# A change to a kernel

A Trainium2 kernel in raw Bass. Each change is traced through the code before it is run; then its result is given, and at the end why.

## The inputs

The reference program's inputs, by name, type and shape:

~~~text
x: float32 [64, 128, 128]
ctx_1024: float32 [64, 120, 128]
mask_BxS2_bf1: bool [64, 120]
L0_attn_in_proj_w: float32 [4640, 128]
L0_attn_z_bias: float32 [256]
L0_attn_conv_w: float32 [4352, 4]
L0_attn_conv_b: float32 [4352]
L0_attn_D: float32 [32]
L0_attn_out_proj_w: float32 [128, 256]
L0_xattn_Wq: float32 [128, 128]
L0_xattn_bq: float32 [128]
L0_xattn_Wk: float32 [128, 128]
L0_xattn_bk: float32 [128]
L0_xattn_Wv: float32 [128, 128]
L0_xattn_bv: float32 [128]
L0_xattn_Wo: float32 [128, 128]
L0_xattn_bo: float32 [128]
L0_ffn_Wg: float32 [8, 128]
L0_ffn_W1: float32 [8, 256, 128]
L0_ffn_b1: float32 [8, 256]
L0_ffn_W2: float32 [8, 256, 128]
L0_ffn_b2: float32 [8, 256]
L0_ffn_W3: float32 [8, 128, 256]
L0_ffn_b3: float32 [8, 128]
L1_attn_Wq: float32 [128, 128]
L1_attn_Wk: float32 [128, 128]
L1_attn_Wv: float32 [128, 128]
L1_xattn_qkv_w: float32 [384, 128]
L1_xattn_qkv_b: float32 [384]
L1_xattn_sa_out_w: float32 [128, 128]
L1_xattn_sa_out_b: float32 [128]
L1_xattn_in_proj_w: float32 [384, 128]
L1_xattn_in_proj_b: float32 [384]
L1_xattn_mha_out_w: float32 [128, 128]
L1_xattn_mha_out_b: float32 [128]
L1_xattn_lin1_w: float32 [512, 128]
L1_xattn_lin1_b: float32 [512]
L1_xattn_lin2_w: float32 [128, 512]
L1_xattn_lin2_b: float32 [128]
L1_xattn_ln1_g: float32 [128]
L1_xattn_ln1_b: float32 [128]
L1_xattn_ln2_g: float32 [128]
L1_xattn_ln2_b: float32 [128]
L1_xattn_ln3_g: float32 [128]
L1_xattn_ln3_b: float32 [128]
L1_ffn_ew: float32 [6, 3]
L1_ffn_act_w: float32 [6]
L1_ffn_We: float32 [20, 128, 128]
L1_ffn_be: float32 [20, 128]
L1_ffn_Wq: float32 [6, 128, 128]
L1_ffn_Wk: float32 [6, 128, 128]
L1_ffn_Wv: float32 [6, 128, 128]
L1_ffn_Wo: float32 [6, 128, 128]
L1_ffn_ln_g: float32 [128]
L1_ffn_ln_b: float32 [128]
~~~

## The kernel

This version passes the check below. Parts that the changes do not touch are left out, as marked.

~~~python
from contextlib import ExitStack
import numpy as np
import concourse.bass as bass
from concourse import mybir
F32 = mybir.dt.float32
BF16 = mybir.dt.bfloat16
U8 = mybir.dt.uint8
U32 = mybir.dt.uint32
ALU = mybir.AluOpType
ACT = mybir.ActivationFunctionType
AX = mybir.AxisListType.X
P = 128
BATCH, TOK, CTX, DM = 64, 128, 120, 128
SLOTS = 4
TRIPS = BATCH // SLOTS
M_HEADS, M_STATE, M_INNER, TAPS = 32, 64, 256, 4
M_XBC = M_INNER + 2 * M_HEADS * M_STATE
M_BC_TILES = (M_XBC - M_INNER) // P
M_C0 = M_BC_TILES // 2
M_PD = M_INNER // M_HEADS
M_STEPS = M_HEADS // 8
CONV_JOBS = 1 + M_BC_TILES // 4
EXPERTS, DFF = 8, 256
FT = DFF // P
NODES, MAX_PREV, EDGES = 6, 5, 20
FF_TILES = 4
NEG_BIG = -1.0e30
WIDE0, WIDE1 = 128, 128
RING = 6
def cell_plan():
    plan, lind = [], 0
    for c in range(NODES):
        n = min(c + 1, MAX_PREV)
        src = c - n
        plan.append(dict(eq=lind + n - 1, ek=lind, ev=lind + n // 2, q=c, k=src + 1, v=src + n // 2 + 1))
        lind += n
    return plan
CELL = cell_plan()
class Attention:
    def __init__(self, n, heads, keys, causal=False, cell=None):
        self.n, self.heads, self.keys, self.causal, self.cell = n, heads, keys, causal, cell
        self.dh = DM // heads
        self.quads = heads // 4
        self.scale = float(1.0 / np.sqrt(np.float32(self.dh)))
CROSS0 = Attention(0, 16, CTX)
SELF1 = Attention(1, 16, TOK, causal=True)
CROSS1 = Attention(2, 8, CTX)
CELLS = [Attention(3 + c, 8, TOK, cell=c) for c in range(NODES)]
ATTENTIONS = [CROSS0, SELF1, CROSS1] + CELLS
MISC = {}
MISC_COLS = 0
# ... lines 52 to 56 left out
ROWS = {}
ROW_COLS = 0
# ... lines 59 to 64 left out
COLS = {}
COL_COLS = 0
# ... lines 67 to 70 left out
SHAPE = {}
SHAPE_COLS = 0
# ... lines 73 to 75 left out
def chain():
    def attention(a):
        if a.cell is not None:
            yield ("edges", a, 1)
        yield ("qkv", a, 1)
        yield ("scores", a, 1)
        yield ("turn_p", a, 1)
        yield ("pv", a, 1)
        if a is not SELF1:
            yield ("turn_o", a, 1)
            yield ("project", a, 1)
    def normed(name):
        yield ("norm", name, 1)
        yield ("turn_x", name, 1)
    yield ("dt", None, 1)
    yield ("z", None, 1)
    yield ("conv", 1, 9)
    yield ("conv", 2, 9)
    yield ("conv_silu", 1, 3)
    yield ("conv", 0, 3)
    yield ("cum", None, 6)
    yield ("conv_silu", 2, 4)
    yield ("conv", 3, 9)
    yield ("conv_silu", 0, 4)
    for c in range(4, CONV_JOBS):
        yield ("conv", c, 9)
        yield ("conv_silu", c - 1, 3)
    yield ("conv_silu", CONV_JOBS - 1, 2)
    yield ("turn_xs", None, 5)
    yield ("ssd", 0, 2)
    for t in range(1, M_STEPS):
        yield ("ssd", t, 9)
        yield ("ssd_out", t - 1, 3 if t > 1 else 2)
    yield ("ssd_out", M_STEPS - 1, 2)
    yield ("gated", None, 1)
    yield ("turn_y", None, 1)
    yield ("mixer_out", None, 1)
# ... lines 113 to 116 left out
    for c in range(EXPERTS * FT // 4):
        yield ("experts_up", c, 1)
    yield ("turn_comb", None, 1)
    yield ("experts_down", None, 1)
    yield from normed("x3")
    yield from attention(SELF1)
    yield from normed("x4")
    yield ("own_values", None, 1)
# ... lines 125 to 135 left out
    yield ("turn_node", None, 1)
    yield ("norm", "node", 1)
    yield ("add_x5", None, 1)
    yield ("norm", "x6", 1)
def engine_times(kind, what):
    residual = ("dve", 0.42, 1.06), ("pool", 1.22, 0.74)
    if kind == "scores":
        if what.quads == 4:
            return ("pool", 0, 3.4), ("pe", 3.6, 3.4), ("dve", 1.1, 4.7), ("act", 2.2, 3.4)
        return ("pool", 0, 1.8), ("pe", 2.05, 1.7), ("dve", 1.05, 2.4), ("act", 2.2, 1.1)
    if kind == "turn_p":
        if what.quads == 4:
            return ("pe", 0, 1.7), (("dve", 1.0, 5.3) if what.causal else ("act", 0.95, 1.9))
        return ("pe", 0, 0.87), ("act", 1.05, 0.96)
    if kind == "pv":
        return (("pe", 0, 0.4), ("dve", 0.6, 1.36), ("pool", 1.5, 0.74)) if what is SELF1 else (("pe", 0, 0.25), ("dve", 0.45, 0.45))
    if kind == "qkv":
        return ("pe", 0, 0.64), (("dve", 0.85, 0.71) if what in (CROSS0, CROSS1) else ("act", 0.85, 0.42))
    if kind == "edges":
        return ("pe", 0, 0.43 * len(what.sources) if hasattr(what, "sources") else 0.8), ("act", 0.85, 1.03)
    if kind == "project":
        return (("pe", 0, 0.43), ("dve", 0.62, 0.26)) if what.cell is not None else (("pe", 0, 0.22), *residual)
    if kind == "norm":
        return (("dve", 0, 0.26),) + ((("pool", 0.45, 0.94),) if what in ("xa", "xb", "xc", "node") else ())
    if kind == "conv":
        return ((("pe", 0, 0.43), ("act", 0.65, 0.69), ("dve", 0.9, 1.56)) if what == 0 else
                (("pe", 0, 0.87), ("act", 1.1, 1.38), ("dve", 1.6, 3.12)))
    if kind == "conv_silu":
        return ("act", 0, 0.52), ("pool", 0.7, 1.5 if what == 0 else 2.55)
    return {
        "dt": (("pe", 0, 1.0), ("act", 1.2, 1.75), ("dve", 2.0, 0.17)),
        "z": (("act", 0, 0.53), ("pool", 0.7, 1.48)),
        "cum": (("pe", 0, 0.25), ("dve", 0.45, 1.64)),
        "turn_xs": (("pe", 0, 0.22), ("act", 0.42, 0.26)),
        "ssd": (("pe", 0, 4.6), ("act", 1.06, 1.5), ("dve", 3.4, 1.2)),
        "ssd_out": (("pe", 0, 0.21),),
        "gated": (("dve", 0, 1.26),),
        "turn_y": (("pe", 0, 0.22), ("act", 0.42, 0.26)),
        "mixer_out": (("pe", 0, 0.6), ("dve", 0.8, 0.73), ("pool", 0.9, 1.26)),
        "turn_x": (("pe", 0, 0.11), ("act", 0.3, 0.16)),
        "turn_o": (("pe", 0, 0.11), ("act", 0.3, 0.16)),
        "gate": (("pe", 0, 0.05), ("dve", 0.42, 0.75)),
        "experts_up": (("pe", 0, 1.71), ("act", 1.07, 1.68), ("pool", 2.4, 2.55), ("dve", 2.75, 1.1)),
        "turn_comb": (("pe", 0, 0.11), ("act", 0.3, 0.16)),
        "experts_down": (("pe", 0, 3.7), ("dve", 2.04, 3.71), ("pool", 4.8, 0.74)),
        "own_values": (("pe", 0, 0.22), ("act", 0.42, 0.25)),
        "own_out": (("pe", 0, 0.22), *residual),
        "lin1": (("pe", 0, 0.87), ("act", 1.2, 1.0)),
        "lin2": (("pe", 0, 0.87), ("dve", 1.16, 1.06), ("pool", 1.22, 0.74)),
        "add_x4": (("dve", 0, 0.73), ("pool", 0.9, 0.74)),
        "turn_node": (("pe", 0, 0.11), ("dve", 0.36, 0.73), ("pool", 0.9, 0.74)),
        "add_x5": (("dve", 0, 0.73), ("pool", 0.9, 0.74)),
    }[kind]
def psum_jobs(kind, what, s):
    if kind == "conv":
        yield (kind, s, what)
    elif kind == "ssd":
        for name in ("decay", "bc"):
            for odd in range(2):
                yield (name, what, s, odd)
    elif kind in ("dt", "cum", "turn_xs", "turn_y", "mixer_out", "gate", "turn_comb", "own_values", "own_out", "lin1", "lin2",
                "turn_node"):
        yield (kind, s)
    elif kind == "turn_x":
        yield (kind, what, s)
    elif kind in ("edges", "qkv", "turn_o", "project"):
        yield (kind, what.n, s)
    elif kind in ("scores", "turn_p"):
        for j in range(what.quads):
            yield (kind, what.n, s, j)
    elif kind == "experts_up":
        yield ("up_g", s, what)
        yield ("up_v", s, what)
    elif kind == "experts_down":
        yield ("down_b", s)
        yield ("down", s, 0)
        yield ("down", s, 1)
HOP = 0.2
NEAR = 0.3
def schedule():
    items = list(chain())
    cost = [sum(t for _, _, t in engine_times(*i[:2])) for i in items]
    left = [sum(cost[k:]) for k in range(len(items) + 1)]
    free = dict(pe=0.0, act=0.0, dve=0.0, pool=0.0)
    ends = [[] for _ in range(SLOTS)]
    released = [0.0] * RING
    silus, blocks, sums, pvs = [0.0, 0.0], [0.0, 0.0], [0.0, 0.0], [0.0]
    unread = {}
    turns = 0
    def times(s):
        kind, what, lag = items[len(ends[s])]
        at = ends[s][-lag] + HOP if len(ends[s]) >= lag else 0.0
        out = []
        for engine, gap, t in engine_times(kind, what):
            at = max(at + gap, free[engine])
            if engine == "pe" and kind not in ("ssd_out", "pv"):
                at = max(at, released[-RING])
            if engine == "act" and kind in ("conv_silu", "experts_up"):
                at = max(at, silus[-2])
            if kind == "scores" and engine == "pool":
                at = max(at, blocks[-2])
            if kind == "ssd" and engine == "dve":
                at = max(at, sums[-2])
            if kind == "pv" and engine == "pe":
                at = max(at, pvs[-1])
            out.append((engine, at, at + t))
        return out
    while any(len(e) < len(items) for e in ends):
        late = [s for s in unread if len(released) - unread[s] >= RING - 1]
        choices = []
        for s in late or range(SLOTS):
            k = len(ends[s])
            if k < len(items) and (items[k][:2] != ("ssd", 0) or turns == s):
                choices.append((times(s)[0][1], -left[k], s))
        soonest = min(choices)[0]
        _, _, s = min((c for c in choices if c[0] <= soonest + NEAR), key=lambda c: c[1:])
        kind, what, _ = items[len(ends[s])]
        held = times(s)
        for engine, _, end in held:
            free[engine] = end
        end = max(t for _, _, t in held)
        if kind == "dt":
            unread[s] = len(released)
        if kind == "z":
            del unread[s]
        released += [end] * len(list(psum_jobs(kind, what, s)))
        if kind in ("conv_silu", "experts_up"):
            silus.append(held[-1 if kind == "conv_silu" else 2][2])
        if kind == "scores":
            blocks.append(held[1][2])
        if kind == "ssd_out":
            sums.append(end)
        if kind == "pv":
            pvs.append(held[1][2])
        ends[s].append(end)
        turns += kind == "gated"
        yield kind, what, s
SCHEDULE = list(schedule())
def order_of(*kinds):
    return {item: i for i, item in enumerate(x for x in SCHEDULE if x[0] in kinds)}
SCORES, PV, CONV, SSD = order_of("scores"), order_of("pv"), order_of("conv"), order_of("ssd")
SILU = order_of("conv_silu", "experts_up")
JOBS = [job for item in SCHEDULE for job in psum_jobs(*item)]
TURN = {job: (i % RING, i // RING + 1) for i, job in enumerate(JOBS)}
def build_decoder(nc, d, out):
    slots = range(SLOTS)
    ctx = ExitStack()
    with ctx:
        def sb(name, shape, dt=F32):
            return ctx.enter_context(nc.sbuf_tensor(name, shape, dt))
        def sem(name):
            return ctx.enter_context(nc.semaphore(name))
        in_w = sb("in_w", [P, M_XBC + M_INNER + M_HEADS])
        up_w = sb("up_w", [P, 2, EXPERTS * DFF])
        down_w = sb("down_w", [P, FT, EXPERTS, DM])
        edge_w = sb("edge_w", [P, EDGES, DM])
        cell_qk_w = sb("cell_qk_w", [P, 2, NODES, P])
        cell_vo_w = sb("cell_vo_w", [P, 2, NODES, DM])
# ... lines 294 to 335 left out
        def w(name):
            o, n = MISC[name]
            return misc_w[:, o:o + n]
        def row(name):
            o, n = ROWS[name]
            return rows[:, o:o + n]
        def col(name, i=0):
            o, n = COLS[name]
            return cols[:, o + i:o + i + 1]
        def colset(name):
            o, n = COLS[name]
            return cols[:, o:o + n]
        def const(name):
            o, n = SHAPE[name]
            return shape_c[:, o:o + n]
        ident = const("ident")
        ones_row = const("tri")[0:1, :]
        def tile(s, i, n=1):
            return big[:, s, i, :] if n == 1 else big[:, s, i:i + n, :]
        def x_T(s):
            return tile(s, 0)
        def attn_T(s, a):
            return tile(s, 1) if a.cell is None else tile(s, 15)
        def attn_N(s, a):
            return tile(s, 4) if a.cell is None else tile(s, 14)
        def edge_T(s, i):
            return tile(s, 7 + i)
        def queries_T(s):
            return tile(s, 11)
        def keys_T(s):
            return tile(s, 12)
        def probs(s, j):
            return tile(s, 16 + 4 * j, 4)
        def values(s, a):
            o = 0 if a.heads == 16 else 144
            return head_values[:, s, o:o + a.heads * (a.dh + 1)].rearrange("p (h c) -> p h c", h=a.heads)
# ... lines 372 to 380 left out
        bank = [ctx.enter_context(nc.psum_tensor(f"bank{i}", [P, 512], F32)) for i in range(RING)]
        acc = [ctx.enter_context(nc.psum_tensor(f"acc{i}", [P, 512], F32)) for i in range(2)]
# ... lines 383 to 419 left out
        WEIGHT_LOADS = 16 * 12
        block = ctx.enter_context(nc.Block())
        def arrived(eng, job):
            b, n = TURN[job]
            eng.wait_ge(bank_full[b], n)
            return bank[b]
        def read_out(ins, job):
            ins.then_inc(bank_read[TURN[job][0]], 1)
        def wait_read(eng, job):
            b, n = TURN[job]
            eng.wait_ge(bank_read[b], n)
        def end_trip(eng, name):
            eng.drain().then_inc(engines_done, 1)
            eng.wait_ge(go[name], 1)
            eng.nop().then_inc(go[name], -1)
        def conv_tiles(c):
            return range(2) if c == 0 else range(4 * c - 2, 4 * c + 2)
        def conv_result(s, c):
            if c == 0:
                return xs_N[:, s, :].rearrange("p (t c) -> p t c", t=2)
            return big[:, s, 4 * c - 4:4 * c, :]
        LN = {"x1": 0, "x2": 1, "x3": 2, "x4": 3, "xa": 4, "xb": 5, "xc": 6, "x5": 7, "node": 8, "x6": 9}
        AFFINE = {"xa": ("g1", "b1", 0), "xb": ("g2", "b2", 1), "xc": ("g3", "b3", 2), "node": ("gc", "bc", 3)}
        def exps_before(a):
            return sum(b.quads for b in ATTENTIONS[:a.n])
        @block.sync
        def _(sync):
            def load_x(i):
                sync.dma_start(x_in_T[:], d["x_T"][i]).then_inc(x_loaded, 16)
            def load_ctx(i):
                sync.dma_start(ctx_T[:], d["ctx_T"][i]).then_inc(ctx_loaded, 16)
                sync.dma_start(mask_u8[:], d["mask"][i].partition_broadcast(P)).then_inc(ctx_loaded, 16)
# ... lines 452 to 460 left out
            def store_and_clear(i):
                for s in slots:
                    sync.wait_ge(x_norm[s], LN["x6"] + 1)
                sync.dma_start(out[i], y[:]).then_inc(stored, 16)
                sync.wait_ge(stored, 16)
                sync.wait_ge(engines_done, 4)
                sync.sem_clear(trip_sems)
                sync.nop().then_inc(stored, -16)
                sync.nop().then_inc(res_loaded, -16)
# ... lines 470 to 487 left out
        def _(pe):
            order = iter(JOBS)
            def claim(job):
                assert next(order) == job, job
                b, n = TURN[job]
                if n > 1:
                    pe.wait_ge(bank_read[b], n - 1)
                for _ in range(17 if job == JOBS[0] else 0):
                    mm(bank[b][:], ident_h[:], causal_h[:, :].unsqueeze(1).to_broadcast([P, 4, P]))
                return bank[b]
            def filled(ins, job):
                ins.then_inc(bank_full[TURN[job][0]], 1)
            def mm(o, lhsT, rhs, start=True, stop=True):
                return pe.matmul(o, lhsT, rhs, start=start, stop=stop, skip_group_check=True)
            pe.wait_ge(weights_in, WEIGHT_LOADS)
            pe.wait_ge(dve_init, 1)
            pe.wait_ge(pool_init, 1)
            with pe.Fori(0, TRIPS):
                pe.wait_ge(x_loaded, 16)
                def projections(s):
                    b = claim(("dt", s))
                    mm(b[:, 0:M_INNER + M_HEADS], x_in_T[:, s, :], in_w[:, M_XBC:], stop=False)
                    filled(mm(b[:, 0:M_INNER], ones_row, row("z_bias")[0:1, :], start=False), ("dt", s))
                def conv_input(s, c):
                    job = ("conv", s, c)
                    b = claim(job)
                    for t, ch in enumerate(conv_tiles(c)):
                        ins = mm(b[:, t * P:(t + 1) * P], in_w[:, ch * P:(ch + 1) * P], x_in_T[:, s, :])
                    filled(ins, job)
                def running_sums(s):
                    b = claim(("cum", s))
                    pe.wait_ge(dt_ready[s], 1)
                    filled(mm(b[0:96, 0:TOK], dt3[:, s].rearrange("p a h -> p (a h)"), const("tri")), ("cum", s))
                def turn_xs(s):
                    b = claim(("turn_xs", s))
                    pe.wait_ge(silu_done, SILU[("conv_silu", 0, s)] + 1)
                    for c in range(2):
                        ins = pe.transpose(b[:, c * P:(c + 1) * P], xs_N[:, s, c * P:(c + 1) * P], ident)
                    filled(ins, ("turn_xs", s))
                def ssd_products(s, t):
                    if t == 0:
                        wait_read(pe, ("cum", s))
                    for odd in range(2):
# ... lines 531 to 533 left out
                        h0 = 8 * t + odd
                        heads = onehot_h[0:96, h0:h0 + 7:2]
                        mm(b[:], cum3[:, s, :], heads.unsqueeze(2).to_broadcast([96, 4, P]), start=False, stop=False)
                        for m in range(4):
                            h = h0 + 2 * m
# ... lines 539 to 542 left out
                    if t == 0:
                        pe.wait_ge(silu_done, SILU[("conv_silu", CONV_JOBS - 1, s)] + 1)
                    for m in range(4):
                        for odd in range(2):
# ... lines 547 to 549 left out
                            if m == 3:
                                filled(ins, ("bc", t, s, odd))
                def ssd_outputs(s, t):
                    u = SSD[("ssd", t, s)]
                    if t == 0:
                        wait_read(pe, ("turn_xs", s))
                        if s > 0:
                            pe.wait_ge(gated_ready[s - 1], 1)
                    for odd in range(2):
                        wait_read(pe, ("bc", t, s, odd))
                    for h in range(8 * t, 8 * t + 8):
                        heads = slice(h * M_PD, min(h * M_PD + WIDE0, M_INNER))
                        ins = mm(acc[0][:, heads], ring_l[:, 2 * (u % 2) + h % 2, h % 8 // 2 * P:(h % 8 // 2 + 1) * P],
                                 xs_N[:, s, heads])
                    ins.then_inc(ssd_read, 1)
                for kind, what, s in SCHEDULE:
                    if kind in ("edges", "qkv", "scores", "turn_p", "pv", "turn_o", "project"):
                        a, n = what, what.n
                    if kind == "dt":
                        projections(s)
                    elif kind == "conv":
                        conv_input(s, what)
                    elif kind == "cum":
                        running_sums(s)
                    elif kind == "turn_xs":
                        turn_xs(s)
                    elif kind == "ssd":
                        ssd_products(s, what)
                    elif kind == "ssd_out":
                        ssd_outputs(s, what)
                    elif kind == "turn_y":
# ... lines 581 to 592 left out
                    elif kind == "turn_x":
                        b = claim((kind, what, s))
                        if what in AFFINE:
                            pe.wait_ge(affine_done[s], AFFINE[what][2] + 1)
                        else:
                            pe.wait_ge(x_norm[s], LN[what] + 1)
                        src = {"x4": x_4[s], "xa": x_a[s]}.get(what, x_N[:, s, :])
                        filled(pe.transpose(b[:, 0:P], src, ident), (kind, what, s))
                    elif kind == "edges":
                        c = CELL[a.cell]
                        b = claim((kind, n, s))
                        if a.cell == 0:
                            wait_read(pe, ("turn_x", "x5", s))
                        else:
                            wait_read(pe, ("project", n - 1, s))
                        for i, (e, src) in enumerate(((c["eq"], c["q"]), (c["ek"], c["k"]), (c["ev"], c["v"]))):
                            ins = mm(b[:, i * P:(i + 1) * P], edge_w[:, e, :], tile(s, src))
                        filled(ins, (kind, n, s))
                    elif kind == "qkv":
                        b = claim((kind, n, s))
                        if a.cell is not None:
                            src_q, src_k, src_v = (edge_T(s, i) for i in range(3))
                            wait_read(pe, ("edges", n, s))
                            wq, wk, wv = cell_qk_w[:, 0, a.cell, :], cell_qk_w[:, 1, a.cell, :], cell_vo_w[:, 0, a.cell, :]
                        else:
                            src_q = x_T(s)
                            src_k = src_v = x_T(s) if a is SELF1 else ctx_T[:, s, :]
                            wait_read(pe, ("turn_x", {CROSS0: "x1", SELF1: "x3", CROSS1: "xa"}[a], s))
                            if a is CROSS0:
                                pe.wait_ge(ctx_loaded, 32)
                            wq, wk, wv = w(f"q{n}"), w(f"k{n}"), w(f"v{n}")
# ... lines 624 to 663 left out
                    elif kind == "turn_o":
                        b = claim((kind, n, s))
                        pe.wait_ge(o_ready, PV[("pv", a, s)] + 1)
                        filled(pe.transpose(b[:, 0:P], attn_N(s, a), ident), (kind, n, s))
                    elif kind == "project":
# ... lines 669 to 723 left out
                    elif kind == "turn_node":
                        b = claim((kind, s))
                        wait_read(pe, ("project", CELLS[-1].n, s))
                        filled(pe.transpose(b[:, 0:P], tile(s, NODES), ident), (kind, s))
                assert next(order, None) is None
                end_trip(pe, "pe")
        @block.scalar
        def _(act):
            with act.Fori(0, TRIPS):
                steps = [0]
                def link(ins):
                    steps[0] += 1
                    ins.then_inc(act_step, 1)
                    act.wait_ge(act_step, steps[0])
                def softplus(s):
                    b = arrived(act, ("dt", s))
                    link(act.activation(sp[:, s, 0, :], b[:, M_INNER:M_INNER + M_HEADS], ACT.Abs))
                    link(act.activation(sp[:, s, 0, :], sp[:, s, 0, :], ACT.Exp, scale=-1.0))
                    act.activation(sp[:, s, 1, :], sp[:, s, 0, :], ACT.Ln, bias=1.0).then_inc(softplus_ready[s], 1)
                def z_halves(s):
                    b = arrived(act, ("dt", s))
                    act.wait_ge(dt_ready[s], 1)
                    act.activation(z_silu[:, s, :], b[:, 0:M_INNER], ACT.Copy, scale=0.5)
                    read_out(act.activation(xs_N[:, s, :], b[:, 0:M_INNER], ACT.Tanh, scale=0.5), ("dt", s))
                def conv_heads(s, c):
                    b = arrived(act, ("conv", s, c))
                    if c == 0:
                        act.wait_ge(z_ready[s], 1)
                    v = conv_result(s, c)
                    for t, ch in enumerate(conv_tiles(c)):
                        ins = act.activation(v[:, t, :], b[:, t * P:(t + 1) * P], ACT.Identity,
                                             scale=col("taps", TAPS * ch + TAPS - 1), bias=col("conv_b", ch))
                    ins.then_inc(conv_head, 1)
                def conv_tanhs(s, c):
                    i = SILU[("conv_silu", c, s)]
                    v = conv_result(s, c)
                    n = v.shape[1]
                    wait_read(act, ("conv", s, c))
                    if i >= 2:
                        act.wait_ge(silu_done, i - 1)
                    act.activation(tanh_v[:, i % 2, 0:n * P].rearrange("p (t c) -> p t c", t=n), v,
                                   ACT.Tanh).then_inc(tanh_done, 1)
                for kind, what, s in SCHEDULE:
                    if kind == "dt":
                        softplus(s)
                    elif kind == "z":
                        z_halves(s)
                    elif kind == "conv":
                        conv_heads(s, what)
                    elif kind == "conv_silu":
                        conv_tanhs(s, what)
                    elif kind == "turn_xs":
                        b = arrived(act, (kind, s))
                        read_out(act.activation(xs_N[:, s, :], b[:, 0:M_INNER], ACT.Copy), (kind, s))
                    elif kind == "ssd":
                        u = SSD[(kind, what, s)]
                        for odd in range(2):
                            job = ("decay", what, s, odd)
                            b = arrived(act, job)
                            if u >= 2 and odd == 0:
                                act.wait_ge(ssd_read, u - 1)
                            read_out(act.activation(ring_l[:, 2 * (u % 2) + odd, :], b[:], ACT.Exp), job)
# ... lines 786 to 791 left out
                    elif kind == "edges":
# ... lines 793 to 798 left out
                        read_out(ins, (kind, what.n, s))
                    elif kind == "qkv" and (what is SELF1 or what.cell is not None):
                        job = (kind, what.n, s)
                        b = arrived(act, job)
                        act.activation(tile(s, 11, 2), b[:, 0:2 * P].rearrange("p (i t) -> p i t", i=2), ACT.Copy)
                        read_out(act.activation(values(s, what)[:, :, 0:what.dh],
                                                b[:, 2 * P:3 * P].rearrange("p (h c) -> p h c", h=what.heads),
                                                ACT.Copy), job)
                    elif kind == "scores":
                        for j in range(what.quads):
                            wait_read(act, (kind, what.n, s, j))
                            sc = probs(s, j)[:, :, 0:what.keys]
                            act.activation(sc, sc, ACT.Exp, scale=what.scale).then_inc(exp_done[s], 1)
                    elif kind == "turn_p" and not what.causal:
                        for j in range(what.quads):
                            job = (kind, what.n, s, j)
# ... lines 815 to 818 left out
                    elif kind == "turn_o":
                        b = arrived(act, (kind, what.n, s))
                        read_out(act.activation(attn_T(s, what), b[:, 0:P], ACT.Copy), (kind, what.n, s))
                    elif kind == "experts_up":
                        b = arrived(act, ("up_g", s, what))
                        i = SILU[(kind, what, s)]
                        u = hid[s][:, 4 * what:4 * what + 4, :]
                        for t in range(4):
# ... lines 827 to 850 left out
        def _(pool):
            pool.memset(minus_half[:], -0.5)
            pool.memset(head_values[:], 1.0).then_inc(pool_init, 1)
            pool.wait_ge(pool_init, 1)
            pool.wait_ge(weights_in, WEIGHT_LOADS)
            with pool.Fori(0, TRIPS):
                steps = [0]
                def link(ins):
                    steps[0] += 1
                    ins.then_inc(pool_step, 1)
                    pool.wait_ge(pool_step, steps[0])
                pool.wait_ge(ctx_loaded, 32)
                pool.tensor_scalar(key_off[:], mask_u8[0:3], -1.0, None, ALU.add).then_inc(mask_ready, 1)
                NORM_OF = {("mixer_out", None): "x1", ("project", CROSS0): "x2", ("experts_down", None): "x3",
                           ("pv", SELF1): "x4", ("own_out", None): "xa", ("project", CROSS1): "xb",
                           ("lin2", None): "xc", ("add_x4", None): "x5", ("turn_node", None): "node",
                           ("add_x5", None): "x6"}
                for kind, what, s in SCHEDULE:
                    name = NORM_OF.get((kind, what))
                    if name is not None:
                        pool.wait_ge(y_stats[s], LN[name] + 1)
                        link(pool.tensor_scalar(rstd[:, s, 0:1], mv[:, s, 1:2], 1e-6 if name == "node" else 1e-5, None,
                                                ALU.add))
                        pool.tensor_tensor(rstd[:, s, 1:2], rstd[:, s, 0:1], minus_half[:],
                                           ALU.pow).then_inc(rstd_ready[s], 1)
                    if kind == "mixer_out":
                        pool.tensor_copy(key_mask[s], mask_u8[:, s, :]).then_inc(mask_turned[s], 1)
                    if kind == "norm" and what in AFFINE:
                        g, b_, _ = AFFINE[what]
                        dst = x_a[s] if what in ("xa", "node") else x_N[:, s, :]
                        pool.wait_ge(x_norm[s], LN[what] + 1)
                        link(pool.tensor_tensor(dst, dst, row(g), ALU.mult))
                        pool.tensor_tensor(dst, dst, row(b_), ALU.add).then_inc(affine_done[s], 1)
                    elif kind == "scores":
                        a = what
                        o = SCORES[(kind, what, s)]
                        wait_read(pool, ("qkv", a.n, s))
                        if o >= 2:
                            a2, s2 = next(k[1:] for k, v in SCORES.items() if v == o - 2)
                            arrived(pool, (kind, a2.n, s2, a2.quads - 1))
                        shape = [P, a.heads, a.keys]
                        pool.tensor_tensor(key_blocks[:, o % 2, 0:a.heads, 0:a.keys],
                                           keys_T(s)[:, 0:a.keys].unsqueeze(1).to_broadcast(shape),
                                           const(f"heads{a.heads}").unsqueeze(2).to_broadcast(shape),
                                           ALU.mult).then_inc(blocks_ready, 1)
                    elif kind in ("conv_silu", "experts_up"):
                        i = SILU[(kind, what, s)]
                        u = conv_result(s, what) if kind == "conv_silu" else hid[s][:, 4 * what:4 * what + 4, :]
                        n = u.shape[1]
                        th = tanh_v[:, i % 2, 0:n * P].rearrange("p (t c) -> p t c", t=n)
# ... lines 901 to 909 left out
        def _(dve):
            inits = [0]
            def settle(ins):
                inits[0] += 1
                ins.then_inc(dve_init_step, 1)
                dve.wait_ge(dve_init_step, inits[0])
# ... lines 916 to 918 left out
            dve.tensor_scalar(neg_onehot_h[:], const("onehot"), -1.0, None, ALU.mult)
            for c, plan in enumerate(CELL):
                for i, e in enumerate((plan["eq"], plan["ek"], plan["ev"])):
                    o = ROWS["ew"][0] + 3 * c + i
                    dve.tensor_scalar(edge_bias[:, 3 * c + i:3 * c + i + 1], col("be", e), rows[:, o:o + 1], None,
# ... lines 924 to 929 left out
            with dve.Fori(0, TRIPS):
                steps = [0]
                def link(ins):
                    steps[0] += 1
                    ins.then_inc(dve_step, 1)
                    dve.wait_ge(dve_step, steps[0])
                def take(ins, job):
                    read_out(ins, job)
                    wait_read(dve, job)
                def y_statistics(s):
                    link(dve.bn_stats(stats[:, s, :], y[:, s, :]))
                    dve.bn_aggr(mv[:, s, :], stats[:, s, :]).then_inc(y_stats[s], 1)
                def normalise(name, s, dst):
                    dve.wait_ge(rstd_ready[s], LN[name] + 1)
                    dve.tensor_scalar(dst, y[:, s, :], mv[:, s, 0:1], rstd[:, s, 1:2], ALU.subtract,
                                      ALU.mult).then_inc(x_norm[s], 1)
                def add_residual(job, s, residual, bias=None):
                    b = arrived(dve, job)
                    take(dve.tensor_tensor(y[:, s, :], b[:, 0:DM], residual, ALU.add), job)
                    if bias is not None:
                        link(dve.tensor_tensor(y[:, s, :], y[:, s, :], row(bias), ALU.add))
                    y_statistics(s)
                def softplus_sum(s):
                    b = arrived(dve, ("dt", s))
                    dve.wait_ge(softplus_ready[s], 1)
                    a_log = b[:, M_INNER:M_INNER + M_HEADS].unsqueeze(1).to_broadcast([P, 3, M_HEADS])
                    ln = sp[:, s, 1, :].unsqueeze(1).to_broadcast([P, 3, M_HEADS])
                    dve.scalar_tensor_tensor(out=dt3[:, s], in0=a_log, scalar=0.0, in1=ln, op0=ALU.max,
                                             op1=ALU.add).then_inc(dt_ready[s], 1)
                def conv_taps(s, c):
                    dve.wait_ge(conv_head, CONV[("conv", c, s)] + 1)
                    b = bank[TURN[("conv", s, c)][0]]
                    v = conv_result(s, c)
                    tiles = conv_tiles(c)
                    first = steps[0]
                    for back in range(1, TAPS):
                        for t, ch in enumerate(tiles):
                            if back > 1:
                                dve.wait_ge(dve_step, first + (back - 2) * len(tiles) + t + 1)
                            ins = dve.scalar_tensor_tensor(out=v[:, t, back:], in0=b[:, t * P:(t + 1) * P - back],
                                                           scalar=col("taps", TAPS * ch + TAPS - 1 - back),
                                                           in1=v[:, t, back:], op0=ALU.mult, op1=ALU.add)
                            if back < TAPS - 1:
                                steps[0] += 1
                                ins.then_inc(dve_step, 1)
                            elif t == len(tiles) - 1:
                                read_out(ins, ("conv", s, c))
                def split_sums(s):
                    job = ("cum", s)
                    b = arrived(dve, job)
                    link(dve.tensor_copy(cum3[:, s, :], b[0:96, 0:TOK]))
                    link(dve.tensor_tensor(cum_rest[:], b[0:96, 0:TOK], cum3[:, s, :], ALU.subtract))
                    link(dve.tensor_copy(cum_mid[:], cum_rest[:]))
                    link(dve.tensor_copy(cum3[32:64, s, :], cum_rest[32:64, :]))
                    link(dve.tensor_tensor(cum_rest[:], cum_rest[:], cum_mid[:], ALU.subtract))
                    take(dve.tensor_copy(cum3[64:96, s, :], cum_rest[64:96, :]), job)
                def decay_products(s, t):
                    u = SSD[("ssd", t, s)]
                    for odd in range(2):
                        b = arrived(dve, ("bc", t, s, odd))
                        wait_read(dve, ("decay", t, s, odd))
                        m = ring_l[:, 2 * (u % 2) + odd, :]
                        read_out(dve.tensor_tensor(m, b[:], m, ALU.mult), ("bc", t, s, odd))
                def gate_output(s):
                    dve.wait_ge(ssd_read, M_STEPS * (s + 1))
                    dve.wait_ge(z_ready[s], 1)
                    xs = xs_N[:, s, :]
                    xs_h = xs.rearrange("p (h c) -> p h c", h=M_HEADS)
                    link(dve.tensor_tensor(xs_h, xs_h, row("D").unsqueeze(2).to_broadcast([P, M_HEADS, M_PD]),
                                           ALU.mult))
                    link(dve.tensor_tensor(xs, acc[0][:, 0:M_INNER], xs, ALU.add))
                    dve.tensor_tensor(xs, xs, z_silu[:, s, :], ALU.mult).then_inc(gated_ready[s], 1)
                for kind, what, s in SCHEDULE:
                    if kind in ("qkv", "scores", "turn_p", "pv", "project"):
                        a, n = what, what.n
                    if kind == "dt":
                        softplus_sum(s)
                    elif kind == "conv":
                        conv_taps(s, what)
                    elif kind == "cum":
                        split_sums(s)
                    elif kind == "ssd":
                        decay_products(s, what)
                    elif kind == "gated":
                        gate_output(s)
                    elif kind == "mixer_out":
                        dve.wait_ge(res_loaded, 16)
                        add_residual((kind, s), s, x_N[:, s, :])
                    elif kind == "norm":
                        dst = {"x4": x_4[s], "xa": x_a[s], "node": x_a[s], "x6": y[:, s, :]}.get(what, x_N[:, s, :])
                        normalise(what, s, dst)
                    elif kind == "qkv" and a in (CROSS0, CROSS1):
                        job = (kind, n, s)
                        b = arrived(dve, job)
                        dve.tensor_scalar(queries_T(s), b[:, 0:TOK], col(f"bq{n}"), None, ALU.add)
                        if a is CROSS0:
                            dve.wait_ge(mask_turned[s], 1)
                            dve.scalar_tensor_tensor(out=keys_T(s)[:, 0:CTX], in0=b[:, P:P + CTX], scalar=col("bk0"),
                                                     in1=key_mask[s], op0=ALU.add, op1=ALU.mult)
                        else:
                            dve.tensor_scalar(keys_T(s)[:, 0:CTX], b[:, P:P + CTX], col(f"bk{n}"), None, ALU.add)
                        bias = row(f"bv{n}")[0:CTX, :].rearrange("p (h c) -> p h c", h=a.heads)
                        read_out(dve.tensor_tensor(values(s, a)[0:CTX, :, 0:a.dh],
                                                   b[0:CTX, 2 * P:3 * P].rearrange("p (h c) -> p h c", h=a.heads),
                                                   bias, ALU.add), job)
                    elif kind == "scores":
                        first = steps[0]
                        banks = []
                        def less_maximum(j):
                            m = top_score[:, s, 4 * j:4 * j + 4]
                            dve.wait_ge(dve_step, first + j + 1)
                            read_out(dve.tensor_tensor(
                                probs(s, j)[:, :, 0:a.keys], banks[j],
                                m.unsqueeze(2).to_broadcast([P, 4, a.keys]), ALU.subtract), (kind, n, s, j))
                        for j in range(a.quads):
                            banks.append(arrived(dve, (kind, n, s, j))[:, 0:4 * a.keys].rearrange(
                                "p (m t) -> p m t", m=4))
                            steps[0] += 1
                            dve.tensor_reduce(top_score[:, s, 4 * j:4 * j + 4], banks[j], AX,
                                              ALU.max).then_inc(dve_step, 1)
                            if j:
                                less_maximum(j - 1)
                        less_maximum(a.quads - 1)
                    elif kind == "turn_p" and a.causal:
                        for j in range(a.quads):
                            dve.wait_ge(exp_done[s], exps_before(a) + j + 1)
                            link(dve.tensor_reduce(sums[:, s, 4 * j:4 * j + 4], probs(s, j), AX, ALU.add))
                            b = arrived(dve, (kind, n, s, j))
                            read_out(dve.tensor_tensor(probs(s, j), b[:].rearrange("p (m t) -> p m t", m=4),
                                                       const("tri").unsqueeze(1).to_broadcast([P, 4, TOK]),
                                                       ALU.mult), (kind, n, s, j))
                    elif kind == "pv":
                        o = PV[(kind, what, s)]
                        dve.wait_ge(pv_done, o + 1)
# ... lines 1064 to 1092 left out
                    elif kind == "experts_up":
                        job = ("up_v", s, what)
                        b = arrived(dve, job)
                        dve.wait_ge(silu_done, SILU[(kind, what, s)] + 1)
                        for t in range(4):
                            ht = hid[s][:, 4 * what + t, :]
# ... lines 1099 to 1148 left out
    def turned(v, n):
        return np.ascontiguousarray(v.reshape(n, P).T)
# ... lines 1151 to 1201 left out
def kernel(**inputs):
    import concourse.bacc as bacc
    from concourse.bass_utils import run_bass_kernel_spmd
    arrays = _host_layout({k: np.asarray(v) for k, v in inputs.items()})
    nc = bacc.Bacc("TRN2", target_bir_lowering=False, num_devices=1)
    d = {k: nc.dram_tensor("in_" + k, v.shape, mybir.dt.from_np(v.dtype), kind="ExternalInput").ap()
         for k, v in arrays.items()}
    out = nc.dram_tensor("out_x", (BATCH, TOK, DM), F32, kind="ExternalOutput").ap()
    build_decoder(nc, d, out.rearrange("(n s) t c -> n t s c", s=SLOTS))
    r = run_bass_kernel_spmd(nc, [{"in_" + k: v for k, v in arrays.items()}], core_ids=[0])
    return r.results[0]["out_x"]
~~~

## The check

Each version is built for the chip and then run in the instruction-level simulator with its race detector on. The run must end, and the outputs must be finite and agree with the reference within bounds. A version can fail by a data race, a semaphore race, a deadlock, NaN or inf, wrong values, a read of memory that it has not written, or a refusal by the build. The simulator fills memory that was never written with NaN and refuses most reads of bytes that still belong to an earlier tile. The race detector takes semaphore waits and drains, with what follows from them, as order. Queue order serves between TensorE's matmuls and transposes, except in the row-tile case below; on another engine it does not order a compute instruction's write after an earlier compute instruction's read, whatever the distance. It also counts as data races, when nothing orders them, two engines on one PSUM bank and 32-partition quadrant, reads included; two matmuls from different row tiles of one tiling mode into one bank and quadrant; and two Pool instructions in which different Q7 cores both read or both write the same 16 partitions, the cores being counted from each operand's start partition. A wait on an engine's compute instruction covers its earlier compute instructions. Most reads of SBUF or PSUM bytes last written under another tensor's name are refused, padding included.

## Change 1, to the kernel above

~~~diff
--- before.py
+++ after.py
@@ -1,3 +1,4 @@
+import bisect
 from contextlib import ExitStack
 import numpy as np
 import concourse.bass as bass
@@ -25,7 +26,7 @@
 NODES, MAX_PREV, EDGES = 6, 5, 20
 FF_TILES = 4
 NEG_BIG = -1.0e30
-WIDE0, WIDE1 = 128, 128
+WIDE0, WIDE1 = 64, 64
 RING = 6
 def cell_plan():
     plan, lind = [], 0
@@ -91,7 +92,7 @@
     yield ("z", None, 1)
     yield ("conv", 1, 9)
     yield ("conv", 2, 9)
-    yield ("conv_silu", 1, 3)
+    yield ("conv_silu", 1, 2)
     yield ("conv", 0, 3)
     yield ("cum", None, 6)
     yield ("conv_silu", 2, 4)
@@ -148,7 +149,8 @@
             return ("pe", 0, 1.7), (("dve", 1.0, 5.3) if what.causal else ("act", 0.95, 1.9))
         return ("pe", 0, 0.87), ("act", 1.05, 0.96)
     if kind == "pv":
-        return (("pe", 0, 0.4), ("dve", 0.6, 1.36), ("pool", 1.5, 0.74)) if what is SELF1 else (("pe", 0, 0.25), ("dve", 0.45, 0.45))
+        pe = ("pe", 0, 0.22 * what.heads)
+        return (pe, ("dve", pe[2] + 0.2, 1.36), ("pool", 1.5, 0.74)) if what is SELF1 else (pe, ("dve", pe[2] + 0.2, 0.45))
     if kind == "qkv":
         return ("pe", 0, 0.64), (("dve", 0.85, 0.71) if what in (CROSS0, CROSS1) else ("act", 0.85, 0.42))
     if kind == "edges":
@@ -167,8 +169,8 @@
         "z": (("act", 0, 0.53), ("pool", 0.7, 1.48)),
         "cum": (("pe", 0, 0.25), ("dve", 0.45, 1.64)),
         "turn_xs": (("pe", 0, 0.22), ("act", 0.42, 0.26)),
-        "ssd": (("pe", 0, 4.6), ("act", 1.06, 1.5), ("dve", 3.4, 1.2)),
-        "ssd_out": (("pe", 0, 0.21),),
+        "ssd": (("pe", 0, 3.2), ("act", 0.85, 1.5), ("dve", 2.3, 1.2)),
+        "ssd_out": (("pe", 0, 1.75),),
         "gated": (("dve", 0, 1.26),),
         "turn_y": (("pe", 0, 0.22), ("act", 0.42, 0.26)),
         "mixer_out": (("pe", 0, 0.6), ("dve", 0.8, 0.73), ("pool", 0.9, 1.26)),
@@ -212,55 +214,71 @@
         yield ("down", s, 1)
 HOP = 0.2
 NEAR = 0.3
+URGENCY = {}
 def schedule():
     items = list(chain())
     cost = [sum(t for _, _, t in engine_times(*i[:2])) for i in items]
     left = [sum(cost[k:]) for k in range(len(items) + 1)]
-    free = dict(pe=0.0, act=0.0, dve=0.0, pool=0.0)
+    busy = dict(pe=[], act=[], dve=[], pool=[])
     ends = [[] for _ in range(SLOTS)]
     released = [0.0] * RING
     silus, blocks, sums, pvs = [0.0, 0.0], [0.0, 0.0], [0.0, 0.0], [0.0]
-    unread = {}
+    last = {}
     turns = 0
+    def gap(engine, at, t):
+        spans = busy[engine]
+        if engine == "pe":
+            return max(at, spans[-1][1]) if spans else at
+        k = len(spans)
+        while k and spans[k - 1][1] > at:
+            k -= 1
+        for a, b in spans[k:]:
+            if at + t <= a:
+                break
+            at = max(at, b)
+        return at
     def times(s):
         kind, what, lag = items[len(ends[s])]
-        at = ends[s][-lag] + HOP if len(ends[s]) >= lag else 0.0
+        done = ends[s][:len(ends[s]) - lag + 1]
+        at = max(done) + HOP if done else 0.0
+        banks = len(list(psum_jobs(kind, what, s)))
         out = []
-        for engine, gap, t in engine_times(kind, what):
-            at = max(at + gap, free[engine])
-            if engine == "pe" and kind not in ("ssd_out", "pv"):
-                at = max(at, released[-RING])
-            if engine == "act" and kind in ("conv_silu", "experts_up"):
-                at = max(at, silus[-2])
+        nominal = 0.0
+        for engine, wait, t in engine_times(kind, what):
+            nominal += wait
+            at += wait
+            if engine == "pe":
+                for k in range(banks):
+                    at = max(at, released[len(released) - RING + k] - k * t / banks)
+            if kind in ("conv_silu", "experts_up") and engine in ("act", "pool"):
+                at = max(at, silus[-2] if engine == "act" else 0, last.get(("silu", engine), 0))
+            if kind == "conv" and engine == "act":
+                at = max(at, last.get(("conv", engine), 0))
             if kind == "scores" and engine == "pool":
-                at = max(at, blocks[-2])
-            if kind == "ssd" and engine == "dve":
+                at = max(at, blocks[-2], last.get(("scores", engine), 0))
+            if kind == "ssd" and engine == "act":
                 at = max(at, sums[-2])
             if kind == "pv" and engine == "pe":
                 at = max(at, pvs[-1])
-            out.append((engine, at, at + t))
+            at = gap(engine, at, t)
+            out.append((engine, at, at + t, at - nominal))
         return out
-    while any(len(e) < len(items) for e in ends):
-        late = [s for s in unread if len(released) - unread[s] >= RING - 1]
-        choices = []
-        for s in late or range(SLOTS):
-            k = len(ends[s])
-            if k < len(items) and (items[k][:2] != ("ssd", 0) or turns == s):
-                choices.append((times(s)[0][1], -left[k], s))
-        soonest = min(choices)[0]
-        _, _, s = min((c for c in choices if c[0] <= soonest + NEAR), key=lambda c: c[1:])
+    def place(s):
         kind, what, _ = items[len(ends[s])]
         held = times(s)
-        for engine, _, end in held:
-            free[engine] = end
-        end = max(t for _, _, t in held)
+        for engine, at, end, _ in held:
+            bisect.insort(busy[engine], (at, end))
+            for name, kinds in (("silu", ("conv_silu", "experts_up")), ("conv", ("conv",)), ("scores", ("scores",))):
+                if kind in kinds:
+                    last[name, engine] = end
+        end = max(t for _, _, t, _ in held)
         if kind == "dt":
             unread[s] = len(released)
         if kind == "z":
-            del unread[s]
-        released += [end] * len(list(psum_jobs(kind, what, s)))
+            released[unread.pop(s)] = end
+        released.extend([end] * len(list(psum_jobs(kind, what, s))))
         if kind in ("conv_silu", "experts_up"):
-            silus.append(held[-1 if kind == "conv_silu" else 2][2])
+            silus.append(next(t for e, _, t, _ in held if e == "pool"))
         if kind == "scores":
             blocks.append(held[1][2])
         if kind == "ssd_out":
@@ -268,14 +286,31 @@
         if kind == "pv":
             pvs.append(held[1][2])
         ends[s].append(end)
-        turns += kind == "gated"
-        yield kind, what, s
-SCHEDULE = list(schedule())
-def order_of(*kinds):
-    return {item: i for i, item in enumerate(x for x in SCHEDULE if x[0] in kinds)}
-SCORES, PV, CONV, SSD = order_of("scores"), order_of("pv"), order_of("conv"), order_of("ssd")
-SILU = order_of("conv_silu", "experts_up")
-JOBS = [job for item in SCHEDULE for job in psum_jobs(*item)]
+        return (kind, what, s), {e: t for e, t, *_ in held}
+    unread = {}
+    while True:
+        choices = []
+        for s in range(SLOTS):
+            while len(ends[s]) < len(items) and "pe" not in {e for e, *_ in engine_times(*items[len(ends[s])][:2])}:
+                yield place(s)
+                turns += items[len(ends[s]) - 1][0] == "gated"
+            k = len(ends[s])
+            if k < len(items) and (items[k][:2] != ("ssd", 0) or turns == s):
+                choices.append((max(t for *_, t in times(s)), -left[k] - URGENCY.get(items[k][0], 0), s))
+        if not choices:
+            if all(len(e) == len(items) for e in ends):
+                return
+            continue
+        soonest = min(choices)[0]
+        yield place(min((c for c in choices if c[0] <= soonest + NEAR), key=lambda c: c[1:])[2])
+PLAN = list(schedule())
+def engine_order(engine):
+    return [item for item, starts in sorted(PLAN, key=lambda p: p[1].get(engine, min(p[1].values())))]
+def order_of(kinds, engine="pe"):
+    return {item: i for i, item in enumerate(x for x in engine_order(engine) if x[0] in kinds)}
+SCORES, PV, CONV, SSD = (order_of((kind,)) for kind in ("scores", "pv", "conv", "ssd"))
+SILU = order_of(("conv_silu", "experts_up"), "act")
+JOBS = [job for item in engine_order("pe") for job in psum_jobs(*item)]
 TURN = {job: (i % RING, i // RING + 1) for i, job in enumerate(JOBS)}
 def build_decoder(nc, d, out):
     slots = range(SLOTS)
@@ -562,7 +597,7 @@
                         ins = mm(acc[0][:, heads], ring_l[:, 2 * (u % 2) + h % 2, h % 8 // 2 * P:(h % 8 // 2 + 1) * P],
                                  xs_N[:, s, heads])
                     ins.then_inc(ssd_read, 1)
-                for kind, what, s in SCHEDULE:
+                for kind, what, s in engine_order("pe"):
                     if kind in ("edges", "qkv", "scores", "turn_p", "pv", "turn_o", "project"):
                         a, n = what, what.n
                     if kind == "dt":
@@ -763,7 +798,7 @@
                         act.wait_ge(silu_done, i - 1)
                     act.activation(tanh_v[:, i % 2, 0:n * P].rearrange("p (t c) -> p t c", t=n), v,
                                    ACT.Tanh).then_inc(tanh_done, 1)
-                for kind, what, s in SCHEDULE:
+                for kind, what, s in engine_order("act"):
                     if kind == "dt":
                         softplus(s)
                     elif kind == "z":
@@ -865,7 +900,7 @@
                            ("pv", SELF1): "x4", ("own_out", None): "xa", ("project", CROSS1): "xb",
                            ("lin2", None): "xc", ("add_x4", None): "x5", ("turn_node", None): "node",
                            ("add_x5", None): "x6"}
-                for kind, what, s in SCHEDULE:
+                for kind, what, s in engine_order("pool"):
                     name = NORM_OF.get((kind, what))
                     if name is not None:
                         pool.wait_ge(y_stats[s], LN[name] + 1)
@@ -999,7 +1034,7 @@
                                            ALU.mult))
                     link(dve.tensor_tensor(xs, acc[0][:, 0:M_INNER], xs, ALU.add))
                     dve.tensor_tensor(xs, xs, z_silu[:, s, :], ALU.mult).then_inc(gated_ready[s], 1)
-                for kind, what, s in SCHEDULE:
+                for kind, what, s in engine_order("dve"):
                     if kind in ("qkv", "scores", "turn_p", "pv", "project"):
                         a, n = what, what.n
                     if kind == "dt":
~~~

### Trace

1. The diff, hunk by hunk:
- `import bisect`: host-side only.
- `WIDE0, WIDE1` go from 128 to 64: matmul widths into `acc[0]` (and, in unseen lines, the pv product).
- `conv_silu` 1 gets lag 2 instead of 3: planner only.
- `engine_times` for pv, ssd and ssd_out: estimates only.
- `schedule()` is rewritten. It places work in gaps per engine, keeps `last` per engine, places items without PE work at once, and yields start times.
- `PLAN`, `engine_order` and `order_of` replace `SCHEDULE`. `SCORES, PV, CONV, SSD` and `JOBS` follow PE order; `SILU` follows ACT order.
- The four engine loops each iterate over their own order. No buffer, bank, semaphore or wait is added or removed.

2. Does the Python run? `order_of((kind,))` tests `x[0] in kinds` on a tuple, which is right. `unread` is bound before the first `place` call. `held` tuples have four fields; `held[1][2]` and `next(t for e, _, t, _ in held if e == "pool")` fit. `times` reuses no name: the loop variable is `wait` and the function is `gap`. `SCHEDULE` is gone and every printed use is converted. Unseen lines may hold another use; nothing is guessed about them.

3. Does the planner end? For slot 1, `("ssd", 0)` needs `turns == 1`. `gated` has DVE work only, so the inner `while` places it and then does `turns += items[len(ends[s]) - 1][0] == "gated"`. Slot 0 is visited before slot 1, so slot 1 becomes eligible in that pass. Empty `choices` either returns or continues. It ends.

4. Is `JOBS` the order PE issues? `next(order) == job` asserts it; both use `engine_order("pe")`. PE placements start at or after `spans[-1][1]`, so PE order is placement order for PE items. Items without PE work fall back to their minimum start and issue nothing there.

5. Narrow width in ssd_out: `slice(h * M_PD, min(h * M_PD + WIDE0, M_INNER))`, with M_PD = 8. Head 0 writes columns 0:64, head 7 writes 56:120, head 8 writes 64:128, head 31 writes 248:256. Column c is written last by head c//8, because later heads start further right. Is a partial sum lost to a start flag? The Trainium skill says that `first_mm` clears bits and not data, and each of these matmuls overwrites. Values are unchanged. PE completes matmuls in program order, so the overwrites land in order. For pv, a head needs dh+1 = 9 or 17 columns, under 64; the lines that use `WIDE1` are left out.

6. CONV counts: DVE waits `dve.wait_ge(conv_head, CONV[("conv", c, s)] + 1)`, with the index in PE order, while ACT increments in ACT order. Could a half-size conv 0 slip into an ACT gap ahead of a longer conv? `at = max(at, last.get(("conv", engine), 0))` forces each conv's ACT span past the previous one placed. PE and ACT orders agree, so the first conv waits 1 and the last of 36 waits 36. DVE may take convs in another order; the thresholds still name the right increments.

7. SILU: ACT waits `silu_done, i - 1`, the parity `i % 2` picks the half of `tanh_v`, and Pool increments. If Pool order differed from ACT order, ACT could overwrite a half that Pool has not read yet. `last.get(("silu", engine), 0)` applies to both `act` and `pool`, so both follow placement order. Slot i also starts after `silus[-2]`, which matches the wait on silu i-2.

8. SCORES: Pool writes `key_blocks[:, o % 2]` with o in PE order and waits for the last bank of score o-2. Pool score spans are chained by `last.get(("scores", engine), 0)`, so Pool meets o = 0, 1, 2 in sequence. Score o = 2 waits on `bank_full` for score 0, filled after its block was read.

9. PV: `o_ready` is awaited at PV+1 in PE order. A PE pv starts at or after `pvs[-1]`, the end of the previous pv's DVE span, so DVE pvs cannot swap.

10. SSD: u in PE order; ACT waits `ssd_read, u - 1`. ssd items of different slots are separated by `turns`. Within a slot, successive ACT spans are equally long with later requests, so gap filling cannot reverse them. For u = 2, ssd_out 0 is placed on PE before ssd 2, so the awaited increment lies behind nothing that needs ssd 2. `acc[0]` for slot 1 still waits `gated_ready[s - 1]`.

11. Can different engine orders make a cycle? It needs a true dependency whose planned starts are reversed. Index the chain: dt 0, z 1, conv1 2, conv2 3, conv_silu1 4, conv0 5, cum 6, conv_silu2 7, conv3 8, conv_silu0 9. With `done = ends[s][:len(ends[s]) - lag + 1]`, conv_silu1 sees indexes 0..2, including conv1; lag 3 would have missed it. conv0 sees 0..2, including z, whose `z_ready` it awaits. conv_silu0 sees 0..5, including conv0. In the middle, conv_silu4 at 13 sees 0..10, with conv4 at 10. Late: conv_silu8 at 20 sees 0..18, with conv8 at 18; turn_xs at 21 sees conv_silu0; ssd0 at 22 sees 0..20; ssd_out3 at 29 sees ssd3 at 27. All are covered.

12. Banks: job j needs job j-6 read. `released[len(released) - RING + k]` is exactly job j-6's entry. The start allows an offset of k*t/banks, so PE may begin an item before its later banks are free. Could the reader R be queued behind the same item's consumer? For ssd, bank 3 is due free at +2.4; ACT's own part holds 0.85 to 2.35 and DVE's starts near +3.15, so an R finishing by 2.4 sits before them. For 16-head scores, the last offset is 2.55 and DVE holds from 1.1 on, so R precedes. For experts_down, offset 2.47 against DVE from 2.04 gives the same. dt's bank is corrected by `released[unread.pop(s)] = end` when z is placed, directly after dt.

13. Do reordered queues expose same-engine reuse across slots? `cum_rest` and `cum_mid` are shared, but `split_sums` links every operation and closes with `take`, which waits for the read. Linking counters are made in each queue's own program order. `stats`, `mv`, `rstd`, `sp`, `cum3`, `hid` and `y` are indexed by s, and later chain stages have lag 1 where printed.

14. Do per-slot counters survive? `x_norm[s]`, `y_stats[s]` and `exp_done[s]` count in chain order; with lag 1, `max(done) + HOP` keeps that order on every engine.

15. Unseen: sync prefetch lines and part of the chain. A load of `x_in_T` tied to a fixed last job could suffer from new orders, but no printed line shows this.

16. Weighing: no printed line gives a fault. The riskiest access is DVE's `conv_taps` reading a bank after ACT under a count from PE order; `last.get(("conv", engine), 0)` closes it. A cycle between queues is the main residual risk, with the unseen prefetch next. The forecast is a pass.

Verdict before the run: it passes the check (chance of passing: 77 in 100).

### Result

The version passed the check.

## Why change 1 passed

A near version deadlocked:

~~~text
DeadlockException: Deadlock detected!
simulate(): machine quiescent with 65 timeline(s) still parked — deadlock:
  core 0 I-183: parked on SemWait { wait: SyncWait { sync_type: semaphore, id: 122, ant_name: Some("bank_read1"), wait_mode: sem_ge_imm, wait_value: Some(1), wait_reg: None }, receive_overhead_ns: 29 }
  core 0 I-3270: parked on SemWait { wait: SyncWait { sync_type: semaphore, id: 123, ant_name: Some("bank_read2"), wait_mode: sem_ge_imm, wait_value: Some(1), wait_reg: None }, receive_overhead_ns: 8 }
[cut]
~~~

From that version to this one:

~~~diff
--- before.py
+++ after.py
@@ -93,5 +93,5 @@
     yield ("conv", 1, 9)
     yield ("conv", 2, 9)
-    yield ("conv_silu", 1, 3)
+    yield ("conv_silu", 1, 2)
     yield ("conv", 0, 3)
     yield ("cum", None, 6)
~~~

Four engines now follow separately sorted queues, so a consumer planned too early on one engine can block its own producer. ACT was the easiest place. `conv_tanhs` does `wait_read(act, ("conv", s, c))`; that read is signalled by DVE's `conv_taps`, which waits for `conv_head`, incremented by ACT's own `conv_heads`. If ACT queues the tanh ahead of that conv's heads, ACT waits on itself.

The guard is `done = ends[s][:len(ends[s]) - lag + 1]`. At `conv_silu` 1, four items are placed: dt, z, conv 1, conv 2. Lag 2 keeps three, conv 1 included; lag 3 keeps only dt and z, so gap filling could put the tanh before conv 1's ACT work. That lag is the only line that differs.

The near version parks on `bank_read1` and `bank_read2`, each wanting 1. Both fit an ACT queue stopped at such a wait; the message names neither engine nor job. Before change 1 lag 3 also stood: all four printed loops followed one `SCHEDULE`, where conv 1 precedes its tanh.

The deciding rule comes from the code: a queue must not wait on work that needs a later entry in that queue. The passing run is on the simulator only; a chip run is not run.

The trace in hindsight. Step 11 decided it: it recounted the lag slices and noted that "lag 3 would have missed it". Its indexes 2, 5, 10, 18 and 27 hold. The pass settles, for the simulator, the residual doubt about cycles between queues, including the bank offsets of step 12 (2.4, 2.55 and about 2.47). Step 15 rested on left-out sync lines, step 5's pv part on an unseen use of `WIDE1`, step 2 on no unseen use of `SCHEDULE`, and step 14 on the partly printed chain.

To carry over. When one shared issue order is split into an order per engine, recount each lag window by hand and check that it contains the producer the consumer waits for, or that another guard of the planner (here PE's placement order, `turns`, `released`, `silus` or `last`) keeps the two in order. A lag that only shaped the old plan may now be all that keeps a queue from waiting on its own later entry.
